# A change to a kernel

A Trainium2 kernel in raw Bass. Each change is traced through the code before it is run; then its result is given, and at the end why.

## The inputs

From the reference program:

~~~python
kernel_name = 'mk_prb_d1_jaxref_r4_0ad9c4'
_drawn_inputs = setup_inputs
def setup_inputs(seed: int=0):
    np.random.seed(seed)
    _w = jnp.asarray
    def _L0_attn_setup():
        import jax, jax.numpy as jnp
        import numpy as np
        NUM_HEADS = 16
        PHI = 1.6180339887
        STRIDE = 4
        LOCAL = 8
        def _strided_allowed(S):
            i = jnp.arange(S)[:, None]
            j = jnp.arange(S)[None, :]
            return (j % STRIDE == 0) | (jnp.abs(i - j) <= LOCAL)
        key = jax.random.key(seed)
        ks = jax.random.split(key, 6)
        B, S, H = (2, 512, 256)
        scale = H ** (-0.5)
        x = jax.random.normal(ks[0], (B, S, H), jnp.float32)
        q_w = jax.random.normal(ks[1], (H, H), jnp.float32) * scale
        k_w = jax.random.normal(ks[2], (H, H), jnp.float32) * scale
        v_w = jax.random.normal(ks[3], (H, H), jnp.float32) * scale
        o_w = jax.random.normal(ks[4], (H, H), jnp.float32) * scale
        o_b = jax.random.normal(ks[5], (H,), jnp.float32) * 0.01
        unity_scale = jnp.asarray(PHI, jnp.float32)
        return {'x': x, 'q_w': q_w, 'k_w': k_w, 'v_w': v_w, 'o_w': o_w, 'o_b': o_b, 'unity_scale': unity_scale}
    _L0_attn_in = _L0_attn_setup()
    def _L0_ffn_setup():
        import jax, jax.numpy as jnp
        import numpy as np
        FP8_MAX = 448.0
        key = jax.random.key(seed)
        k_x, k_w, k_b = jax.random.split(key, 3)
        B, S, IN, OUT = (4, 2048, 256, 256)
        x = jax.random.normal(k_x, (B, S, IN), dtype=jnp.float32)
        w_fp32 = jax.random.normal(k_w, (OUT, IN), dtype=jnp.float32)
        weight_fp8 = w_fp32.astype(jnp.float8_e4m3fn).astype(jnp.float32)
        bias = jax.random.normal(k_b, (OUT,), dtype=jnp.float32)
        input_scale = jnp.ones((1,), dtype=jnp.float32)
        weight_scale = jnp.ones((1,), dtype=jnp.float32)
        return {'x': x, 'weight_fp8': weight_fp8, 'bias': bias, 'input_scale': input_scale, 'weight_scale': weight_scale}
    _L0_ffn_in = _L0_ffn_setup()
    _d = {'L0_attn_x': _L0_attn_in['x'], 'L0_attn_q_w': _L0_attn_in['q_w'], 'L0_attn_k_w': _L0_attn_in['k_w'], 'L0_attn_v_w': _L0_attn_in['v_w'], 'L0_attn_o_w': _L0_attn_in['o_w'], 'L0_attn_o_b': _L0_attn_in['o_b'], 'L0_attn_unity_scale': _L0_attn_in['unity_scale'], 'L0_ffn_weight_fp8': _L0_ffn_in['weight_fp8'], 'L0_ffn_bias': _L0_ffn_in['bias'], 'L0_ffn_input_scale': _L0_ffn_in['input_scale'], 'L0_ffn_weight_scale': _L0_ffn_in['weight_scale']}
    _x0 = _d['L0_attn_x']
    _d['L0_attn_x'] = jax.random.normal(jax.random.fold_in(jax.random.key(seed), 1), (4, 2048, 256), dtype=_x0.dtype)
    del _x0
    return _d
def setup_inputs(seed=0):
    import zlib
    import numpy as np
    out = dict(_drawn_inputs(seed))
    spreads = {}
    factors = {'L0_attn_q_w': 8.0,
     'L0_attn_k_w': 8.0,
     'L0_attn_v_w': 8.0,
     'L0_attn_o_w': 8.0,
     'L0_attn_o_b': 200.0,
     'L0_ffn_bias': 3.561}
    for name, (base, spread) in spreads.items():
        noise = np.random.default_rng([zlib.crc32(name.encode()), seed]).standard_normal(out[name].shape)
        drawn = base * np.exp(spread * noise) if base else spread * noise
        out[name] = jnp.asarray(drawn.astype(out[name].dtype))
    for name, factor in factors.items():
        out[name] = (out[name] * factor).astype(out[name].dtype)
    return out
~~~

## The kernel

This version passes the check below. Parts that the changes do not touch are left out, as marked.

~~~python
from contextlib import ExitStack
import concourse.bass as bass
from concourse import mybir
F32 = mybir.dt.float32
BF16 = mybir.dt.bfloat16
F16 = mybir.dt.float16
I32 = mybir.dt.int32
ALU = mybir.AluOpType
ACT = mybir.ActivationFunctionType
AX_X = mybir.AxisListType.X
B, S, H = 4, 2048, 256
NH, D = 16, 16
P = 128
KC = H // P
CH = 512
TT = CH // P
CPB = S // CH
G, HG = 4, 4
NIT = B * G
STEPS = NIT * CPB
STRIDE, LOCAL = 4, 8
NS = S // STRIDE
WIN = (P + 2 * LOCAL) // STRIDE * (STRIDE - 1)
WSTEP = P // STRIDE * (STRIDE - 1)
WPAD = LOCAL // STRIDE * (STRIDE - 1)
PARTS = 3
KR = 6 * D
KM = KR + PARTS
UNIT = NS + WIN
KTAIL = 32
QSLOTS = 4
K_PARTS = (0, 1, 2, 0, 1, 0)
Q_PARTS = (0, 0, 0, 1, 1, 2)
VW = 2 * D
EPS = 1e-5
FP8_MAX = 448.0
FP8_MIN_NORMAL = 2.0 ** -6
ROUND = 1.5 * 2.0 ** 20
BIG = 1e30
MASKS = 3
def chunks(eng, body):
    for n in range(-1, 3):
        body(0, n)
    with eng.Fori(0, B - 2) as j:
        for n in range(3, 3 + CPB):
            body(j, n)
    for n in range(B * CPB - CPB - 1, B * CPB):
        body(0, n)
def load_k(eng, dram, k_op, loaded, it, rows=range(len(K_PARTS))):
# ... lines 50 to 57 left out
def part_project(nc, io, dram, keep):
    with ExitStack() as ctx:
        def sb(name, shape, dt=F32):
            return ctx.enter_context(nc.sbuf_tensor(name, shape, dt))
        def sem(name):
            return ctx.enter_context(nc.semaphore(name))
        ps = ctx.enter_context(nc.psum_tensor("ps_project", [P, 8, CH], F32))
# ... lines 65 to 96 left out
        rest_loaded = sem("rest_loaded")
        masks_ready = sem("masks_ready")
        ones_set = sem("first_ones_set")
# ... lines 100 to 130 left out
        base = keep["base"].rearrange("p (c t) f -> p c (t f)", t=TT)
        x_in = keep["base"].rearrange("p (c t) f -> p c t f", t=TT)
        spare = keep["base"].rearrange("p t f -> p (t f)")[:, (B - 1) * S // P * H:]
        key_mask_f = spare[:, 0:MASKS * CH].rearrange("p (m n) -> p m n", m=MASKS)
        max_mask_f = spare[:, MASKS * CH:MASKS * (CH + UNIT)].rearrange("p (m n) -> p m n", m=MASKS)
        zeros = spare[0:NIT, -LOCAL * HG * VW // 2:]
        block = ctx.enter_context(nc.Block())
        def half(j, n):
            return CPB // 2 * j + n // 2
        @block.sync
        def _(sp):
            sp.dma_start(x_in[:, 0], x_rows[0]).then_inc(x_loaded[0], 16)
            sp.dma_start(unity[:, 0:1], io["unity"].partition_broadcast(P)).then_inc(unity_loaded, 16)
            sp.dma_start(scales[:, 0:1], io["input_scale"].partition_broadcast(P)).then_inc(scales_loaded, 16)
            sp.dma_start(scales[:, 1:2], io["weight_scale"].partition_broadcast(P)).then_inc(scales_loaded, 16)
            sp.dma_start(bias[:], io["ffn_bias"].partition_broadcast(P)).then_inc(scales_loaded, 16)
            sp.dma_start(bias_o[:], io["o_b"].partition_broadcast(P)).then_inc(scales_loaded, 16)
            sp.dma_start(keep["ident"][:], io["ident"]).then_inc(ident_loaded, 16)
            sp.dma_start(x_in[:, 1], x_rows[1]).then_inc(x_loaded[1], 16)
            sp.dma_start(wq[:], io["q_w"].rearrange("(k p) f -> p k f", p=P)).then_inc(wq_loaded, 16)
            for w, name in ((wk, "k_w"), (wv, "v_w")):
                sp.dma_start(w[:], io[name].rearrange("(k p) f -> p k f", p=P)).then_inc(w_loaded, 16)
            sp.dma_start(w8[:], io["w8T"].rearrange("(k p) f -> p k f", p=P)).then_inc(w8_loaded, 16)
            sp.dma_start(max_mask_f, io["max_mask"].rearrange("m p n -> p m n")).then_inc(rest_loaded, 16)
            sp.dma_start(key_mask_f, io["key_mask"].rearrange("m p n -> p m n")).then_inc(rest_loaded, 16)
            sp.dma_start(keep["wo"][:], io["o_w"].rearrange("(k p) f -> p k f", p=P)).then_inc(rest_loaded, 16)
            sp.wait_ge(zeros_set, 1)
            for edge in (0, LOCAL + S):
                for half_edge in range(2):
                    rows = slice(edge + half_edge * LOCAL // 2, edge + (half_edge + 1) * LOCAL // 2)
                    sp.dma_start(dram["v"][:, rows, :].rearrange("i t w -> i (t w)"), zeros).then_inc(pads_stored, 16)
            def body(j, n):
                c = CPB * j + n
                if not (isinstance(c, int) and c + 3 > B * CPB - 1):
                    sp.wait_ge(xn_ready, c + 2)
                    if isinstance(c, int) and c == 2:
                        sp.wait_ge(masks_ready, 3)
                        sp.wait_ge(pads_stored, 16 * 4)
                    sp.dma_start(x_in[:, c + 3], x_rows[c + 3]).then_inc(x_loaded[(n + 1) % 2], 16)
                if isinstance(c, int) and c < 0:
                    return
                b4, cq, k = (j + n // CPB) * G, n % CPB, n % 2
                pair = (j + n // CPB) * KC
                ns = CH // STRIDE
                for w, part in ((0, 0), (0, 1), (1, 0), (0, 2), (1, 1), (None, None), (1, 2)):
                    if w is None:
                        sp.wait_ge(v_copied, c + 1)
                        for t in range(TT):
                            row = LOCAL + cq * CH + t * P
                            sp.dma_start(dram["v"][bass.ds(b4, G), row:row + P, :].rearrange("g p w -> p g w"),
                                         v_sb[:, k, t].rearrange("p (g h) w -> p g (h w)", g=G)).then_inc(v_stored[k], 16)
                        continue
                    sp.wait_ge((hi_ready, mid_ready, lo_ready)[part], 2 * c + w + 1)
                    spans = [(cq * ns, 0, ns), (NS + cq * (CH - ns), ns, CH)] if w else [(cq * CH, 0, CH)]
                    pairs = dram["qk"][w][part].rearrange("(m u) r s -> m (u r) s", u=2)
                    for to, a, e in spans:
                        sp.dma_start(
                            pairs[bass.ds(pair, KC), :, to:to + e - a].rearrange("m r s -> r m s"),
                            qk_parts[:, k, w, part, :, a:e]).then_inc(qk_stored[k], 16)
                if isinstance(c, int) and c == B * CPB - CPB:
                    for par in range(2):
                        sp.wait_ge(qk_stored[par], 16 * 9 * half(j, n))
                    load_k(sp, dram, keep["k_op"], keep["k_loaded"][0], 0)
                    load_q(sp, dram, keep["q_op"], keep["q_loaded"][0], 0, 0, 0)
            chunks(sp, body)
            sp.wait_ge(pads_stored, 16 * 4)
            for k in range(2):
                sp.wait_ge(qk_stored[k], 16 * 9 * B * CPB // 2)
                sp.wait_ge(v_stored[k], 16 * TT * B * CPB // 2)
        @block.gpsimd
        def _(pool):
            nc.gpsimd.memset(zeros, 0.0).then_inc(zeros_set, 1)
            nc.gpsimd.memset(v_sb[:, 0, :, :, D:VW], 1.0).then_inc(v_set, 1)
            nc.gpsimd.memset(v_sb[:, 1, :, :, D:VW], 1.0).then_inc(v_set, 1)
            def body(j, n):
                c = CPB * j + n
                k = n % 2
                if isinstance(c, int) and c < 0:
                    return
                pool.wait_ge(power_ready, c + 1)
                if not (isinstance(c, int) and c < 1):
                    pool.wait_ge(f_ready, c)
                    pool.wait_ge(lo_ready, 2 * c)
                nc.gpsimd.tensor_tensor(quant[:], quant[:], power[:], ALU.add).then_inc(sum_ready, 1)
                pool.wait_ge(sum_ready, c + 1)
                pool.wait_ge(hi_ready, 2 * c + 1)
                nc.gpsimd.tensor_tensor(y8[:, k], quant[:], power[:], ALU.subtract).then_inc(y8_ready, 1)
                if isinstance(c, int) and c == 1:
                    pool.wait_ge(y8_ready, 2)
                    nc.gpsimd.memset(keep["k_op"][KR:KM, 0:HG * S], -1.0).then_inc(ones_set, 1)
                    pool.wait_ge(ones_set, 1)
                if isinstance(c, int) and c == 0:
                    pool.wait_ge(rest_loaded, 16 * 3)
                    nc.gpsimd.tensor_copy(keep["max_mask"][:], max_mask_f).then_inc(masks_ready, 1)
                    nc.gpsimd.tensor_copy(keep["key_mask"][:], key_mask_f).then_inc(masks_ready, 1)
                    nc.gpsimd.tensor_copy(keep["ident_bf"][:], keep["ident"][:]).then_inc(masks_ready, 1)
                    pool.wait_ge(masks_ready, 3)
                    pool.wait_ge(pads_stored, 16 * 4)
            chunks(pool, body)
        @block.scalar
# ... lines 231 to 236 left out
            def body(j, n):
                c = CPB * j + n
                k = n % 2
                main = not (isinstance(c, int) and c < 0)
                ahead = not (isinstance(c, int) and c + 1 > B * CPB - 1)
                if main:
                    act.wait_ge(q_ready, c + 1)
                    if not (isinstance(c, int) and c < 2):
                        act.wait_ge(qk_stored[k], 16 * 9 * half(j, n))
                    nc.scalar.activation(qk_parts[:, k, 0, 0], ps_q, ACT.Copy).then_inc(hi_ready, 1)
                if ahead:
                    act.wait_ge(t_ready, c + 2)
                    if not (isinstance(c, int) and c < 1):
                        act.wait_ge(v_ready, c)
                        act.wait_ge(scaled_ready, c)
                    nc.scalar.activation(xnT[:, (n + 1) % 2], ps_t, ACT.Copy).then_inc(xnT_ready, 1)
                if main:
                    act.wait_ge(rest_ready, 2 * c + 1)
                    nc.scalar.activation(qk_parts[:, k, 0, 1], rest[:, 0], ACT.Copy).then_inc(mid_ready, 1)
                if ahead:
                    if not main:
                        act.wait_ge(bias_ready, 4)
                    else:
                        act.wait_ge(y8_ready, c + 1)
                    act.wait_ge(xnT_ready, c + 2)
                    nc.scalar.activation(quant[:], xnT[:, (n + 1) % 2], ACT.Copy,
                                         scale=scales[:, 2:3]).then_inc(scaled_ready, 1)
                deviation(j, n, 2)
                if main:
                    act.wait_ge(k_ready, c + 1)
                    nc.scalar.activation(qk_parts[:, k, 1, 0], ps_k, ACT.Copy).then_inc(hi_ready, 1)
                    act.wait_ge(rest_ready, 2 * c + 2)
                    nc.scalar.activation(qk_parts[:, k, 1, 1], rest[:, 1], ACT.Copy).then_inc(mid_ready, 1)
                    act.wait_ge(v_ready, c + 1)
                    if isinstance(c, int) and c == 0:
                        act.wait_ge(v_set, 2)
                    if not (isinstance(c, int) and c < 2):
                        act.wait_ge(v_stored[k], 16 * TT * half(j, n))
                    nc.scalar.activation(
                        v_sb[:, k].rearrange("p t h w -> p (t h) w")[:, :, 0:D],
                        ps_v.rearrange("p a (t w) -> p (a t) w", w=D), ACT.Copy).then_inc(v_copied, 1)
# ... lines 278 to 362 left out
            def body(j, n):
                c, k = CPB * j + n, n % 2
                main = not (isinstance(c, int) and c < 0)
                if main and not (isinstance(c, int) and c < 1):
                    add_linear(c - 1)
                row_stats(j, n + 2)
                if main:
                    cut(c, k, 0)
                variance(j, n + 2)
                fp8_power(j, n + 1)
                if isinstance(c, int) and c == -1:
                    prepare_linear()
                deviation(j, n + 2)
                if main:
                    cut(c, k, 1)
                    low_part(c, k, 0)
                normalise(j, n + 2)
                if main:
                    low_part(c, k, 1)
# ... lines 382 to 461 left out
ROUNDS = NS // P + 1
ENTRIES = ROUNDS * HG + 1
S_BANKS = 3
OUTS = 3
FIRST, LAST = -2, STEPS + 2
def entries(s):
    out = []
    for r in range(ROUNDS - 1):
        if r == 1 and -1 <= s and s + 1 < STEPS:
            out.append(("negmax",))
        if 0 <= s < STEPS:
            out += [("far", r, h) for h in range(HG // 2)]
            out += [("near", h) for h in range(HG) if max(h, 1) == r]
            out += [("far", r, h) for h in range(HG // 2, HG)]
    return out
def part_attend(nc, dram, keep, out):
    class Step:
        def __init__(self, j, n):
            self.j, self.n = j, n
        def at(self, d=0):
            return 2 * CPB * self.j + self.n + d
        def exists(self, d=0):
            return not isinstance(self.at(d), int) or 0 <= self.at(d) < STEPS
        def queries(self, d=0):
            return (self.n + d) % CPB
        def slot(self, d=0):
            return (self.n + d) % QSLOTS
        def iteration(self, d=0):
            return 2 * self.j + (self.n + d) // CPB
        def parity(self, d=0):
            return (self.n + d) // CPB % 2
        def half_iteration(self, d=0):
            return self.j + (self.n + d) // CPB // 2
        def entries(self):
            return entries(self.n)
# ... lines 497 to 500 left out
        def entry(self, kind, d=0):
            return self.begun(d) + entries(self.n + d).index(kind) + 1
        def bank(self, kind):
            return (1 + self.entries().index(kind)) % S_BANKS if self.n >= 0 else 0
# ... lines 505 to 517 left out
    with ExitStack() as ctx:
        def sb(name, shape, dt=F32):
            return ctx.enter_context(nc.sbuf_tensor(name, shape, dt))
        def sem(name):
            return ctx.enter_context(nc.semaphore(name))
        ps = ctx.enter_context(nc.psum_tensor("ps_attend", [P, 8, CH], F32))
        ps_s = [ps[:, i] for i in range(S_BANKS)]
        ps_u = [ps[:, S_BANKS + 2 * i:S_BANKS + 2 * i + 2].rearrange("p a k -> p (a k)") for i in range(2)]
        ps_o = ps[:, S_BANKS + 4]
        q_op = keep["q_op"]
        k_op = [keep["k_op"], sb("k_op1", [P, HG * S + KTAIL], BF16)]
# ... lines 529 to 534 left out
        negmax = sb("negmax", [P, 2, PARTS, HG, TT], BF16)
        negmax_rows = sb("negmax_rows", [PARTS * HG * TT, 2, P], BF16)
# ... lines 537 to 539 left out
        tails_set = sem("tails_set")
        ones_set = sem("ones_set")
# ... lines 542 to 549 left out
        u_used = sem("u_used")
        peak_chain = sem("peak_chain")
        negmax_ready = sem("negmax_ready")
        negmax_stored = sem("negmax_stored")
        negmax_loaded = sem("negmax_loaded")
        sums_stored = sem("sums_stored")
        sums_loaded = sem("sums_loaded")
# ... lines 557 to 570 left out
        def load_heads(eng, b, n, i):
            rows = dram["attn"][bass.ds(b * G + 2 * i, 2), :, n * CH:(n + 1) * CH].rearrange(
                "g (h r) s -> (g h) r s", r=VW)
            eng.dma_start(heads[:, n, i], rows[:, 0:D]).then_inc(heads_loaded[n], 16)
        block = ctx.enter_context(nc.Block())
        def window(h, tile):
            return h * S + NS - WPAD + WSTEP * tile
        @block.gpsimd
        def _(pool):
            for par in range(2):
                nc.gpsimd.memset(k_op[par][:, HG * S:], 0.0).then_inc(tails_set, 1)
            pool.wait_ge(tails_set, 2)
            nc.gpsimd.memset(k_op[1][KR:KM, 0:HG * S], -1.0).then_inc(ones_set, 1)
            pool.wait_ge(ones_set, 1)
            def add_bias(c):
                rows = base[:, c].rearrange("p (t f) -> p t f", t=TT)
                nc.gpsimd.tensor_tensor(rows, rows, keep["bias"][:].unsqueeze(1).broadcast_to([P, TT, H]),
                                        ALU.add).then_inc(bias_added, 1)
            def body(st):
                if st.exists(-3):
                    rows = out_rows[:, (st.n - 3) % OUTS]
                    pool.wait_ge(negmax_ready, min(st.at(1), STEPS))
                    pool.wait_ge(shares_loaded, 16 * st.at(-2))
                    nc.gpsimd.tensor_tensor(rows, rows, share_rows[:], ALU.mult).then_inc(attn_ready, 1)
                if st.exists(2):
                    if st.exists(-3):
                        pool.wait_ge(attn_ready, st.at(-2))
                    pool.wait_ge(u_used, st.units() + HG * TT)
                    done, parts, top = 3 * st.at(2), negmax[:, st.n % 2], peak[:, st.n % 2]
                    nc.gpsimd.tensor_copy(parts[:, 0], top).then_inc(peak_chain, 1)
                    pool.wait_ge(peak_chain, done + 1)
                    nc.gpsimd.tensor_tensor(peak_rest[:], top, parts[:, 0], ALU.subtract).then_inc(peak_chain, 1)
                    pool.wait_ge(peak_chain, done + 2)
                    nc.gpsimd.tensor_copy(parts[:, 1], peak_rest[:]).then_inc(peak_chain, 1)
                    pool.wait_ge(peak_chain, done + 3)
                    nc.gpsimd.tensor_tensor(parts[:, 2], peak_rest[:], parts[:, 1],
                                            ALU.subtract).then_inc(negmax_ready, 1)
                if st.exists() and st.n % G == 1:
                    add_bias(st.n // G)
            unrolled(body)
        @block.sync
        def _(sp):
            def load_v(it, par, windows=range(-1, STRIDE - 1)):
                v = dram["v"][it]
                for r in windows:
# ... lines 616 to 618 left out
                    else:
                        to = v_op[par][r:WIN:STRIDE - 1, NS // P:, :]
                        src = bass.AP(tensor=v.tensor, offset=v.offset + (1 + r) * HG * VW,
                                      ap=[[STRIDE * HG * VW, WIN // 3], [P * HG * VW, S // P], [1, HG * VW]])
                    sp.dma_start(to, src).then_inc(v_loaded[par], 16)
            load_v(0, 0)
            def load_piece(st, piece):
                place, it, par = st.queries(), st.iteration(CPB), st.parity(CPB)
                if not st.exists() or not st.exists(CPB - place):
                    return
# ... lines 629 to 637 left out
            def body(st):
                if st.n >= 1:
                    sp.wait_ge(s_ready, st.begun())
                if st.exists(3):
                    load_q(sp, dram, q_op, q_loaded[st.slot(3)], st.iteration(3), st.queries(3), st.slot(3))
                elif st.at(3) < STEPS + CPB:
                    if st.at(3) == STEPS:
                        for k in range(OUTS):
                            sp.wait_ge(attn_stored[k], 16 * len(range(k, G * CPB, OUTS)))
                    for i in range(KC):
                        load_heads(sp, 0, st.slot(3), i)
                load_piece(st, 0)
                if st.exists(-3):
                    sp.wait_ge(attn_ready, st.at(-2))
                    cols = slice(st.queries(-3) * CH, (st.queries(-3) + 1) * CH)
                    sp.dma_start(dram["attn"][st.iteration(-3), :, cols], out_rows[:, (st.n - 3) % OUTS]
                                 ).then_inc(attn_stored[(st.n - 3) % OUTS], 16)
                if st.exists(-2):
                    sp.wait_ge(shares_ready, st.at(-1))
                    sp.dma_start(dram["shares"].rearrange("h (p w) -> (h p) w", w=HG * CH // P), shares[:]
                                 ).then_inc(shares_stored, 16)
                if st.exists(-1):
                    sp.wait_ge(out_copied, st.at())
                    sp.dma_start(dram["sums"], out_rows[D::VW, (st.n - 1) % OUTS]).then_inc(sums_stored, 16)
                load_piece(st, 1)
                if st.exists(-2):
                    sp.wait_ge(shares_stored, 16 * st.at(-1))
                    sp.dma_start(share_rows[:], dram["shares"].unsqueeze(1).broadcast_to([HG, VW, CH])
                                 ).then_inc(shares_loaded, 16)
                if st.exists(-1):
                    sp.wait_ge(sums_stored, 16 * st.at())
                    sp.dma_start(sums[:], dram["sums"].rearrange("h (p w) -> (h p) w", w=HG * CH // P)
                                 ).then_inc(sums_loaded, 16)
# ... lines 671 to 677 left out
        def _(act):
            def copy_out(st):
                act.wait_ge(pv_done, ROUNDS * st.at())
                if st.exists(-1 - OUTS):
                    act.wait_ge(attn_stored[(st.n - 1) % OUTS], 16 * ((st.n - 1) // OUTS))
                nc.scalar.activation(out_rows[:, (st.n - 1) % OUTS], ps_o, ACT.Copy).then_inc(out_copied, 1)
            def store_negmax(st):
                par = st.n % 2
                act.wait_ge(s_used, st.entry(("negmax",)))
                act.dma_start(dram["negmax"][par].rearrange("a (k q) -> (a k) q", q=P),
                              negmax_rows[:, par]).then_inc(negmax_stored, 16)
            def load_negmax(st):
                act.wait_ge(negmax_stored, 16 * st.at(2))
                act.dma_start(q_op[KR:KM, st.slot(1)].rearrange("a h s -> a (h s)"),
                              dram["negmax"][st.n % 2]).then_inc(negmax_loaded, 16)
            def body(st):
                todo = st.entries()
                for kind in todo:
                    act.wait_ge(s_ready, st.entry(kind))
                    if kind[0] == "negmax":
                        if st.n >= 1:
                            act.wait_ge(negmax_stored, 16 * st.at())
                        ins = nc.scalar.activation(negmax_rows[:, st.n % 2],
                                                   ps_s[st.bank(kind)][0:PARTS * HG * TT, 0:P], ACT.Copy)
                    elif kind[0] == "far":
                        r, h = kind[1:]
                        if h == 0 and st.n >= 1:
                            act.wait_ge(pv_done, ROUNDS * st.at(-1) + r + 1)
                        ins = nc.scalar.activation(probs[:, r, h], ps_s[st.bank(kind)], ACT.Exp)
                    else:
                        h = kind[1]
                        if h == 0 and st.n >= 1:
                            act.wait_ge(pv_done, ROUNDS * st.at())
                        ins = nc.scalar.activation(probs[0:WIN, ROUNDS - 1, h], ps_s[st.bank(kind)][0:WIN], ACT.Exp)
                    ins.then_inc(s_used, 1)
                    if kind == ("far", 1, 1) and st.n >= 1:
                        copy_out(st)
                    if ("negmax",) in todo:
                        if kind == ("far", 1, 1) or st.n == -1:
                            store_negmax(st)
                        if kind == ("far", 2, 1) or st.n == -1:
                            load_negmax(st)
                if st.n == STEPS:
                    copy_out(st)
            unrolled(body)
# ... lines 723 to 737 left out
        def _(dve):
            def body(st):
                def turn_sums():
                    dve.wait_ge(sums_loaded, 16 * st.at(-1))
                    if st.exists(-3):
                        dve.wait_ge(shares_stored, 16 * st.at(-2))
                    nc.vector.reciprocal(shares[:], sums[:]).then_inc(shares_ready, 1)
                if st.exists(-2) and not st.exists(2):
                    turn_sums()
                for i in range(HG * TT if st.exists(2) else 0):
                    if i == HG and st.exists(-2):
                        turn_sums()
                    tile, h = i // HG, i % HG
                    mask = {0: 0, S // P - 1: 2}.get(st.queries(2) * TT + tile, 1)
                    dve.wait_ge(u_ready, st.units() + i + 1)
                    nc.vector.tensor_tensor_reduce(masked[:, i % 2], ps_u[i % 2][:, 0:UNIT], keep["max_mask"][:, mask], 1.0,
                                                   -3e38, ALU.add, ALU.max,
                                                   peak[:, st.n % 2, h, tile:tile + 1]).then_inc(u_used, 1)
            unrolled(body)
            dve.wait_ge(bias_added, B * CPB)
            with dve.Fori(0, B) as j:
                for n in range(CPB):
                    c = CPB * j + n
                    dve.wait_ge(y_ready, c + 1)
                    nc.vector.tensor_tensor(base[:, c], ps_y[n].rearrange("p a f -> p (a f)"), base[:, c],
                                            ALU.add).then_inc(total_ready, 1)
        @block.tensor
        def _(pe):
            def score(st, kind):
                q, k, bank = q_op[0:KM, st.slot()], k_op[st.parity()], ps_s[st.bank(kind)]
                if kind == ("far", 0, 0):
                    pe.wait_ge(negmax_loaded, 16 * st.at(1))
                    if st.n == 1:
                        pe.wait_ge(ones_set, 1)
                if not (st.n <= 0 and st.entry(kind) <= S_BANKS):
                    pe.wait_ge(s_used, st.entry(kind) - S_BANKS)
                if kind[0] == "negmax":
                    pe.wait_ge(negmax_ready, st.at(2))
                    parts = negmax[:, (st.n + 1) % 2].rearrange("p a h t -> p (a h t)")
                    ins = nc.tensor.matmul(bank[0:PARTS * HG * TT, 0:P], parts, keep["ident_bf"][:], start=True, stop=True)
                elif kind[0] == "far":
                    r, h = kind[1:]
                    ins = nc.tensor.matmul(bank, k[0:KM, h * S + r * P:h * S + (r + 1) * P], q[:, h],
                                           start=True, stop=True)
                else:
                    h = kind[1]
                    mask = {0: 0, CPB - 1: 2}.get(st.queries(), 1)
                    nc.tensor.matmul(bank, keep["ident_bf"][:], keep["key_mask"][:, mask], start=True, stop=False)
                    for t in range(TT):
                        at = window(h, st.queries() * TT + t)
                        ins = nc.tensor.matmul(bank[:, t * P:(t + 1) * P], k[0:KM, at:at + P],
                                               q[:, h, t * P:(t + 1) * P], start=False, stop=(t == TT - 1))
                ins.then_inc(s_ready, 1)
            def unit(st, tile, h):
                i = tile * HG + h
                q, k = q_op[0:KR, st.slot(2)], k_op[st.parity(2)]
                if i == 0:
                    pe.wait_ge(q_loaded[st.slot(2)], 16 * len(Q_PARTS) * (st.iteration(2) + 1))
                    if st.queries(2) == 0:
                        pe.wait_ge(k_loaded[st.parity(2)], 16 * len(K_PARTS) * (st.half_iteration(2) + 1))
                if i >= 2 or st.n > FIRST:
                    pe.wait_ge(u_used, st.units() + i - 1)
                at = window(h, st.queries(2) * TT + tile)
                cols = q[:, h, tile * P:(tile + 1) * P]
                nc.tensor.matmul(ps_u[i % 2][:, 0:NS], cols, k[0:KR, h * S:h * S + NS], start=True, stop=True)
                nc.tensor.matmul(ps_u[i % 2][:, NS:UNIT], cols, k[0:KR, at:at + WIN],
                                 start=True, stop=True).then_inc(u_ready, 1)
            def weigh(st, d, r):
                v = v_op[st.parity(d)]
                if r == 0:
                    if st.queries(d) == 0:
                        pe.wait_ge(v_loaded[st.parity(d)], 64 * (st.half_iteration(d) + 1))
                    if st.n + d >= 1:
                        pe.wait_ge(out_copied, st.at(d))
                if r < ROUNDS - 1:
                    pe.wait_ge(s_used, st.entry(("far", r, HG - 1), d))
                    for h in range(HG):
                        ins = nc.tensor.matmul(ps_o[h * VW:(h + 1) * VW], v[:, r, h * VW:(h + 1) * VW], probs[:, r, h],
                                               start=(r == 0), stop=False)
                else:
                    pe.wait_ge(s_used, st.entry(("near", HG - 1), d))
                    for t in range(TT):
                        tile = NS // P + st.queries(d) * TT + t
                        for h in range(HG):
                            ins = nc.tensor.matmul(ps_o[h * VW:(h + 1) * VW, t * P:(t + 1) * P],
                                                   v[0:WIN, tile, h * VW:(h + 1) * VW],
                                                   probs[0:WIN, r, h, t * P:(t + 1) * P],
                                                   start=False, stop=(t == TT - 1))
                ins.then_inc(pv_done, 1)
            def body(st):
                for r in range(ROUNDS - 1):
                    if ("negmax",) in st.entries() and r == 1:
                        score(st, ("negmax",))
                    for h in range(HG):
                        if st.exists(2):
                            unit(st, r, h)
                        if st.exists():
                            score(st, ("far", r, h))
                        if r == 0 and h % 2 == 1 and st.exists(-1):
                            weigh(st, -1, ROUNDS - 2 + h // 2)
                        if h == HG // 2 - 1 and st.exists():
                            for kind in [("near", n) for n in range(HG) if max(n, 1) == r]:
                                score(st, kind)
                    if r >= 1 and st.exists():
                        weigh(st, 0, r - 1)
            def project(j, n):
                c = CPB * j + n
                pe.wait_ge(heads_loaded[n], 16 * KC * (j + 1))
                if not isinstance(c, int):
                    pe.wait_ge(total_ready, c - CPB + 1)
                elif n == 0:
                    pe.wait_ge(s_used, ENTRIES * STEPS)
                    pe.wait_ge(u_used, HG * TT * STEPS)
                    pe.wait_ge(out_copied, STEPS)
                for t in range(TT):
                    for i in range(KC):
# ... lines 854 to 864 left out
def build(nc, io, out):
    dram = {
        "qk": [nc.dram_tensor(f"{n}_parts_dram", [PARTS, NIT, HG * D, S], BF16).ap() for n in "qk"],
        "v": nc.dram_tensor("v_dram", [NIT, LOCAL + S + LOCAL, HG * VW], F32).ap(),
        "attn": nc.dram_tensor("attn_dram", [NIT, HG * VW, S], F32).ap(),
        "sums": nc.dram_tensor("sums_dram", [HG, CH], F32).ap(),
        "shares": nc.dram_tensor("shares_dram", [HG, CH], F32).ap(),
        "negmax": nc.dram_tensor("negmax_dram", [2, PARTS, HG * CH], BF16).ap(),
    }
    with ExitStack() as ctx:
        def sb(name, shape, dt=F32):
            return ctx.enter_context(nc.sbuf_tensor(name, shape, dt))
        keep = {
            "ident": sb("ident", [P, P]),
            "ident_bf": sb("ident_bf", [P, P], BF16),
            "max_mask": sb("max_mask", [P, MASKS, UNIT], BF16),
            "key_mask": sb("key_mask", [P, MASKS, CH], BF16),
            "base": sb("base", [P, B * S // P, H]),
            "bias": sb("bias", [P, H]),
            "q_op": sb("q_op", [P, QSLOTS, HG, CH], BF16),
            "k_op": sb("k_op0", [P, HG * S + KTAIL], BF16),
            "q_loaded": [ctx.enter_context(nc.semaphore(f"q_loaded{i}")) for i in range(QSLOTS)],
            "k_loaded": [ctx.enter_context(nc.semaphore(f"k_loaded{i}")) for i in range(2)],
            "wo": sb("wo", [P, KC, H]),
        }
        part_project(nc, io, dram, keep)
        part_attend(nc, dram, keep, out)
def kernel(L0_attn_x, L0_attn_q_w, L0_attn_k_w, L0_attn_v_w, L0_attn_o_w, L0_attn_o_b, L0_attn_unity_scale,
           L0_ffn_weight_fp8, L0_ffn_bias, L0_ffn_input_scale, L0_ffn_weight_scale):
    import numpy as np
# ... lines 895 to 899 left out
    near = np.abs(rel[:, None] - q[None, :]) <= LOCAL
    seen = np.stack([np.stack([near] * TT, 1)] * MASKS)
    seen[0, :, 0] &= (rel >= 0)[:, None]
    seen[MASKS - 1, :, TT - 1] &= (rel < P)[:, None]
    key_mask = np.zeros((MASKS, P, CH), np.float32)
    key_mask[:, :WIN] = np.where(seen, np.float32(0), np.float32(-BIG)).reshape(MASKS, WIN, CH)
    max_mask = np.zeros((MASKS, P, UNIT), np.float32)
    for m, tile in enumerate((0, 1, TT - 1)):
        max_mask[m, :, NS:] = np.where(seen[m, :, tile].T, np.float32(0), np.float32(-BIG))
    def columns(w):
        w = np.asarray(w).reshape(H, KC, G // KC, HG, D)
        return np.ascontiguousarray(w.transpose(0, 1, 2, 4, 3)).reshape(H, H)
    arrays = {
# ... lines 913 to 922 left out
        "weight_scale": np.asarray(L0_ffn_weight_scale),
        "ident": np.eye(P, dtype=np.float32),
        "max_mask": np.ascontiguousarray(max_mask),
        "key_mask": np.ascontiguousarray(key_mask),
    }
    nc = bacc.Bacc("TRN2", target_bir_lowering=False, num_devices=1)
    io = {n: nc.dram_tensor(f"in_{n}", a.shape, mybir.dt.from_np(a.dtype), kind="ExternalInput").ap()
          for n, a in arrays.items()}
    out = nc.dram_tensor("out", [B, S, H], F32, kind="ExternalOutput").ap()
# ... lines 932 to 935 left out
~~~

## The check

Each version is built for the chip and then run in the instruction-level simulator with its race detector on. The run must end, and the outputs must be finite and agree with the reference within bounds. A version can fail by a data race, a semaphore race, a deadlock, NaN or inf, wrong values, a read of memory that it has not written, or a refusal by the build. The simulator fills memory that was never written with NaN and refuses most reads of bytes that still belong to an earlier tile.

## Change 1, to the kernel above

~~~diff
--- before.py
+++ after.py
@@ -33,10 +33,11 @@
 Q_PARTS = (0, 0, 0, 1, 1, 2)
 VW = 2 * D
 EPS = 1e-5
+BANDS = ((1, 18), (6, 6), (21, 5))
 FP8_MAX = 448.0
 FP8_MIN_NORMAL = 2.0 ** -6
 ROUND = 1.5 * 2.0 ** 20
-BIG = 1e30
+BIG = 2.0 ** 100
 MASKS = 3
 def chunks(eng, body):
     for n in range(-1, 3):
@@ -131,8 +132,7 @@
         base = keep["base"].rearrange("p (c t) f -> p c (t f)", t=TT)
         x_in = keep["base"].rearrange("p (c t) f -> p c t f", t=TT)
         spare = keep["base"].rearrange("p t f -> p (t f)")[:, (B - 1) * S // P * H:]
-        key_mask_f = spare[:, 0:MASKS * CH].rearrange("p (m n) -> p m n", m=MASKS)
-        max_mask_f = spare[:, MASKS * CH:MASKS * (CH + UNIT)].rearrange("p (m n) -> p m n", m=MASKS)
+        max_mask_f = spare[:, 0:MASKS * UNIT].rearrange("p (m n) -> p m n", m=MASKS)
         zeros = spare[0:NIT, -LOCAL * HG * VW // 2:]
         block = ctx.enter_context(nc.Block())
         def half(j, n):
@@ -152,7 +152,10 @@
                 sp.dma_start(w[:], io[name].rearrange("(k p) f -> p k f", p=P)).then_inc(w_loaded, 16)
             sp.dma_start(w8[:], io["w8T"].rearrange("(k p) f -> p k f", p=P)).then_inc(w8_loaded, 16)
             sp.dma_start(max_mask_f, io["max_mask"].rearrange("m p n -> p m n")).then_inc(rest_loaded, 16)
-            sp.dma_start(key_mask_f, io["key_mask"].rearrange("m p n -> p m n")).then_inc(rest_loaded, 16)
+            sp.dma_start(keep["k_op"][KM:P], io["near_k"].bitcast(BF16)).then_inc(keep["bands_loaded"], 16)
+            for slot in range(QSLOTS):
+                sp.dma_start(keep["q_op"][KM:P, slot], io["near_q"].bitcast(BF16)[:, slot * CH:(slot + 1) * CH].unsqueeze(1)
+                             .broadcast_to([P - KM, HG, CH])).then_inc(keep["bands_loaded"], 16)
             sp.dma_start(keep["wo"][:], io["o_w"].rearrange("(k p) f -> p k f", p=P)).then_inc(rest_loaded, 16)
             sp.wait_ge(zeros_set, 1)
             for edge in (0, LOCAL + S):
@@ -164,7 +167,7 @@
                 if not (isinstance(c, int) and c + 3 > B * CPB - 1):
                     sp.wait_ge(xn_ready, c + 2)
                     if isinstance(c, int) and c == 2:
-                        sp.wait_ge(masks_ready, 3)
+                        sp.wait_ge(masks_ready, 2)
                         sp.wait_ge(pads_stored, 16 * 4)
                     sp.dma_start(x_in[:, c + 3], x_rows[c + 3]).then_inc(x_loaded[(n + 1) % 2], 16)
                 if isinstance(c, int) and c < 0:
@@ -217,14 +220,13 @@
                 nc.gpsimd.tensor_tensor(y8[:, k], quant[:], power[:], ALU.subtract).then_inc(y8_ready, 1)
                 if isinstance(c, int) and c == 1:
                     pool.wait_ge(y8_ready, 2)
-                    nc.gpsimd.memset(keep["k_op"][KR:KM, 0:HG * S], -1.0).then_inc(ones_set, 1)
+                    nc.gpsimd.memset(keep["k_op"][KR:KM], -1.0).then_inc(ones_set, 1)
                     pool.wait_ge(ones_set, 1)
                 if isinstance(c, int) and c == 0:
-                    pool.wait_ge(rest_loaded, 16 * 3)
+                    pool.wait_ge(rest_loaded, 16 * 2)
                     nc.gpsimd.tensor_copy(keep["max_mask"][:], max_mask_f).then_inc(masks_ready, 1)
-                    nc.gpsimd.tensor_copy(keep["key_mask"][:], key_mask_f).then_inc(masks_ready, 1)
                     nc.gpsimd.tensor_copy(keep["ident_bf"][:], keep["ident"][:]).then_inc(masks_ready, 1)
-                    pool.wait_ge(masks_ready, 3)
+                    pool.wait_ge(masks_ready, 2)
                     pool.wait_ge(pads_stored, 16 * 4)
             chunks(pool, body)
         @block.scalar
@@ -464,17 +466,17 @@
 S_BANKS = 3
 OUTS = 3
 FIRST, LAST = -2, STEPS + 2
+SCORES = (
+    ("far", 0, 0), ("far", 0, 1), ("far", 0, 2), ("negmax",), ("far", 0, 3),
+    ("far", 1, 0), ("far", 1, 1), ("near", 0), ("far", 1, 2), ("far", 1, 3),
+    ("near", 1), ("far", 2, 0), ("far", 2, 1), ("far", 2, 2), ("near", 2),
+    ("near", 3), ("far", 2, 3), ("far", 3, 0), ("far", 3, 1), ("far", 3, 2),
+    ("far", 3, 3),
+)
 def entries(s):
-    out = []
-    for r in range(ROUNDS - 1):
-        if r == 1 and -1 <= s and s + 1 < STEPS:
-            out.append(("negmax",))
-        if 0 <= s < STEPS:
-            out += [("far", r, h) for h in range(HG // 2)]
-            out += [("near", h) for h in range(HG) if max(h, 1) == r]
-            out += [("far", r, h) for h in range(HG // 2, HG)]
-    return out
-def part_attend(nc, dram, keep, out):
+    return [kind for kind in SCORES
+            if (-1 <= s and s + 1 < STEPS if kind == ("negmax",) else 0 <= s < STEPS)]
+def part_attend(nc, io, dram, keep, out):
     class Step:
         def __init__(self, j, n):
             self.j, self.n = j, n
@@ -550,7 +552,6 @@
         u_used = sem("u_used")
         peak_chain = sem("peak_chain")
         negmax_ready = sem("negmax_ready")
-        negmax_stored = sem("negmax_stored")
         negmax_loaded = sem("negmax_loaded")
         sums_stored = sem("sums_stored")
         sums_loaded = sem("sums_loaded")
@@ -578,9 +579,9 @@
         @block.gpsimd
         def _(pool):
             for par in range(2):
-                nc.gpsimd.memset(k_op[par][:, HG * S:], 0.0).then_inc(tails_set, 1)
+                nc.gpsimd.memset(k_op[par][0:KR, HG * S:], 0.0).then_inc(tails_set, 1)
             pool.wait_ge(tails_set, 2)
-            nc.gpsimd.memset(k_op[1][KR:KM, 0:HG * S], -1.0).then_inc(ones_set, 1)
+            nc.gpsimd.memset(k_op[1][KR:KM], -1.0).then_inc(ones_set, 1)
             pool.wait_ge(ones_set, 1)
             def add_bias(c):
                 rows = base[:, c].rearrange("p (t f) -> p t f", t=TT)
@@ -622,6 +623,7 @@
                                       ap=[[STRIDE * HG * VW, WIN // 3], [P * HG * VW, S // P], [1, HG * VW]])
                     sp.dma_start(to, src).then_inc(v_loaded[par], 16)
             load_v(0, 0)
+            sp.dma_start(k_op[1][KM:P], io["near_k"].bitcast(BF16)).then_inc(keep["bands_loaded"], 16)
             def load_piece(st, piece):
                 place, it, par = st.queries(), st.iteration(CPB), st.parity(CPB)
                 if not st.exists() or not st.exists(CPB - place):
@@ -681,22 +683,17 @@
                 if st.exists(-1 - OUTS):
                     act.wait_ge(attn_stored[(st.n - 1) % OUTS], 16 * ((st.n - 1) // OUTS))
                 nc.scalar.activation(out_rows[:, (st.n - 1) % OUTS], ps_o, ACT.Copy).then_inc(out_copied, 1)
-            def store_negmax(st):
-                par = st.n % 2
+            def move_negmax(st):
                 act.wait_ge(s_used, st.entry(("negmax",)))
-                act.dma_start(dram["negmax"][par].rearrange("a (k q) -> (a k) q", q=P),
-                              negmax_rows[:, par]).then_inc(negmax_stored, 16)
-            def load_negmax(st):
-                act.wait_ge(negmax_stored, 16 * st.at(2))
-                act.dma_start(q_op[KR:KM, st.slot(1)].rearrange("a h s -> a (h s)"),
-                              dram["negmax"][st.n % 2]).then_inc(negmax_loaded, 16)
+                act.dma_start(q_op[KR:KM, st.slot(1)].rearrange("a h (t q) -> a (h t) q", q=P),
+                              negmax_rows[:, st.n % 2]).then_inc(negmax_loaded, 16)
             def body(st):
                 todo = st.entries()
                 for kind in todo:
                     act.wait_ge(s_ready, st.entry(kind))
                     if kind[0] == "negmax":
                         if st.n >= 1:
-                            act.wait_ge(negmax_stored, 16 * st.at())
+                            act.wait_ge(negmax_loaded, 16 * st.at())
                         ins = nc.scalar.activation(negmax_rows[:, st.n % 2],
                                                    ps_s[st.bank(kind)][0:PARTS * HG * TT, 0:P], ACT.Copy)
                     elif kind[0] == "far":
@@ -713,10 +710,8 @@
                     if kind == ("far", 1, 1) and st.n >= 1:
                         copy_out(st)
                     if ("negmax",) in todo:
-                        if kind == ("far", 1, 1) or st.n == -1:
-                            store_negmax(st)
-                        if kind == ("far", 2, 1) or st.n == -1:
-                            load_negmax(st)
+                        if kind == ("far", 0, 3) or st.n == -1:
+                            move_negmax(st)
                 if st.n == STEPS:
                     copy_out(st)
             unrolled(body)
@@ -764,9 +759,11 @@
         @block.tensor
         def _(pe):
             def score(st, kind):
-                q, k, bank = q_op[0:KM, st.slot()], k_op[st.parity()], ps_s[st.bank(kind)]
+                q, k, bank = q_op[:, st.slot()], k_op[st.parity()], ps_s[st.bank(kind)]
                 if kind == ("far", 0, 0):
                     pe.wait_ge(negmax_loaded, 16 * st.at(1))
+                    if st.n == 0:
+                        pe.wait_ge(keep["bands_loaded"], 16 * (QSLOTS + 2))
                     if st.n == 1:
                         pe.wait_ge(ones_set, 1)
                 if not (st.n <= 0 and st.entry(kind) <= S_BANKS):
@@ -777,16 +774,14 @@
                     ins = nc.tensor.matmul(bank[0:PARTS * HG * TT, 0:P], parts, keep["ident_bf"][:], start=True, stop=True)
                 elif kind[0] == "far":
                     r, h = kind[1:]
-                    ins = nc.tensor.matmul(bank, k[0:KM, h * S + r * P:h * S + (r + 1) * P], q[:, h],
+                    ins = nc.tensor.matmul(bank, k[0:KM, h * S + r * P:h * S + (r + 1) * P], q[0:KM, h],
                                            start=True, stop=True)
                 else:
                     h = kind[1]
-                    mask = {0: 0, CPB - 1: 2}.get(st.queries(), 1)
-                    nc.tensor.matmul(bank, keep["ident_bf"][:], keep["key_mask"][:, mask], start=True, stop=False)
                     for t in range(TT):
                         at = window(h, st.queries() * TT + t)
-                        ins = nc.tensor.matmul(bank[:, t * P:(t + 1) * P], k[0:KM, at:at + P],
-                                               q[:, h, t * P:(t + 1) * P], start=False, stop=(t == TT - 1))
+                        ins = nc.tensor.matmul(bank[0:WIN, t * P:(t + 1) * P], k[:, at:at + WIN],
+                                               q[:, h, t * P:(t + 1) * P], start=True, stop=True)
                 ins.then_inc(s_ready, 1)
             def unit(st, tile, h):
                 i = tile * HG + h
@@ -825,21 +820,66 @@
                                                    start=False, stop=(t == TT - 1))
                 ins.then_inc(pv_done, 1)
             def body(st):
-                for r in range(ROUNDS - 1):
-                    if ("negmax",) in st.entries() and r == 1:
+                def ahead(i):
+                    if st.exists(2):
+                        unit(st, i // HG, i % HG)
+                def far(r, h):
+                    if st.exists():
+                        score(st, ("far", r, h))
+                def near(h):
+                    if st.exists():
+                        score(st, ("near", h))
+                def maxima():
+                    if ("negmax",) in st.entries():
                         score(st, ("negmax",))
-                    for h in range(HG):
-                        if st.exists(2):
-                            unit(st, r, h)
-                        if st.exists():
-                            score(st, ("far", r, h))
-                        if r == 0 and h % 2 == 1 and st.exists(-1):
-                            weigh(st, -1, ROUNDS - 2 + h // 2)
-                        if h == HG // 2 - 1 and st.exists():
-                            for kind in [("near", n) for n in range(HG) if max(n, 1) == r]:
-                                score(st, kind)
-                    if r >= 1 and st.exists():
-                        weigh(st, 0, r - 1)
+                def weigh_last(r):
+                    if st.exists(-1):
+                        weigh(st, -1, r)
+                def weigh_own(r):
+                    if st.exists():
+                        weigh(st, 0, r)
+                far(0, 0)
+                ahead(0)
+                ahead(1)
+                far(0, 1)
+                far(0, 2)
+                weigh_last(3)
+                ahead(2)
+                maxima()
+                ahead(3)
+                far(0, 3)
+                far(1, 0)
+                far(1, 1)
+                ahead(4)
+                weigh_last(4)
+                ahead(5)
+                near(0)
+                ahead(6)
+                far(1, 2)
+                far(1, 3)
+                ahead(7)
+                near(1)
+                ahead(8)
+                far(2, 0)
+                far(2, 1)
+                ahead(9)
+                weigh_own(0)
+                ahead(10)
+                far(2, 2)
+                near(2)
+                ahead(11)
+                near(3)
+                ahead(12)
+                far(2, 3)
+                far(3, 0)
+                ahead(13)
+                weigh_own(1)
+                ahead(14)
+                far(3, 1)
+                far(3, 2)
+                far(3, 3)
+                ahead(15)
+                weigh_own(2)
             def project(j, n):
                 c = CPB * j + n
                 pe.wait_ge(heads_loaded[n], 16 * KC * (j + 1))
@@ -869,7 +909,6 @@
         "attn": nc.dram_tensor("attn_dram", [NIT, HG * VW, S], F32).ap(),
         "sums": nc.dram_tensor("sums_dram", [HG, CH], F32).ap(),
         "shares": nc.dram_tensor("shares_dram", [HG, CH], F32).ap(),
-        "negmax": nc.dram_tensor("negmax_dram", [2, PARTS, HG * CH], BF16).ap(),
     }
     with ExitStack() as ctx:
         def sb(name, shape, dt=F32):
@@ -878,17 +917,17 @@
             "ident": sb("ident", [P, P]),
             "ident_bf": sb("ident_bf", [P, P], BF16),
             "max_mask": sb("max_mask", [P, MASKS, UNIT], BF16),
-            "key_mask": sb("key_mask", [P, MASKS, CH], BF16),
             "base": sb("base", [P, B * S // P, H]),
             "bias": sb("bias", [P, H]),
             "q_op": sb("q_op", [P, QSLOTS, HG, CH], BF16),
             "k_op": sb("k_op0", [P, HG * S + KTAIL], BF16),
             "q_loaded": [ctx.enter_context(nc.semaphore(f"q_loaded{i}")) for i in range(QSLOTS)],
             "k_loaded": [ctx.enter_context(nc.semaphore(f"k_loaded{i}")) for i in range(2)],
+            "bands_loaded": ctx.enter_context(nc.semaphore("bands_loaded")),
             "wo": sb("wo", [P, KC, H]),
         }
         part_project(nc, io, dram, keep)
-        part_attend(nc, dram, keep, out)
+        part_attend(nc, io, dram, keep, out)
 def kernel(L0_attn_x, L0_attn_q_w, L0_attn_k_w, L0_attn_v_w, L0_attn_o_w, L0_attn_o_b, L0_attn_unity_scale,
            L0_ffn_weight_fp8, L0_ffn_bias, L0_ffn_input_scale, L0_ffn_weight_scale):
     import numpy as np
@@ -901,11 +940,21 @@
     seen = np.stack([np.stack([near] * TT, 1)] * MASKS)
     seen[0, :, 0] &= (rel >= 0)[:, None]
     seen[MASKS - 1, :, TT - 1] &= (rel < P)[:, None]
-    key_mask = np.zeros((MASKS, P, CH), np.float32)
-    key_mask[:, :WIN] = np.where(seen, np.float32(0), np.float32(-BIG)).reshape(MASKS, WIN, CH)
     max_mask = np.zeros((MASKS, P, UNIT), np.float32)
     for m, tile in enumerate((0, 1, TT - 1)):
         max_mask[m, :, NS:] = np.where(seen[m, :, tile].T, np.float32(0), np.float32(-BIG))
+    place = np.arange(-WPAD, S - NS + WPAD)
+    rows = np.concatenate([np.arange(n)[:, None] == place // size % n for size, n in BANDS])
+    close = np.abs(STRIDE * (place // 3) + 1 + place % 3 - np.arange(S)[:, None]) <= LOCAL
+    near_q = np.where(rows.astype(int) @ close.T.astype(int), np.float32(0), np.float32(-BIG))
+    near_k = np.zeros((P - KM, HG * S + KTAIL), np.float32)
+    for h in range(HG):
+        near_k[:, h * S + NS:(h + 1) * S] = rows[:, WPAD:-WPAD]
+        near_k[:, h * S + NS - WPAD:h * S + NS] = 1
+    for h in range(HG + 1):
+        near_k[:, h * S:h * S + WPAD] = 1
+    def bf16_bits(a):
+        return np.ascontiguousarray(a.astype(np.float32).view(np.uint32) >> 16).astype(np.uint16)
     def columns(w):
         w = np.asarray(w).reshape(H, KC, G // KC, HG, D)
         return np.ascontiguousarray(w.transpose(0, 1, 2, 4, 3)).reshape(H, H)
@@ -923,7 +972,8 @@
         "weight_scale": np.asarray(L0_ffn_weight_scale),
         "ident": np.eye(P, dtype=np.float32),
         "max_mask": np.ascontiguousarray(max_mask),
-        "key_mask": np.ascontiguousarray(key_mask),
+        "near_q": bf16_bits(near_q),
+        "near_k": bf16_bits(near_k),
     }
     nc = bacc.Bacc("TRN2", target_bir_lowering=False, num_devices=1)
     io = {n: nc.dram_tensor(f"in_{n}", a.shape, mybir.dt.from_np(a.dtype), kind="ExternalInput").ap()
~~~

### Trace

1. The diff, in order.
 - Constants: `BANDS` is new and `BIG` becomes 2^100.
 - Part 1 staging: `key_mask_f` goes and `max_mask_f` moves to `spare[:, 0:1860]`.
 - Part 1 loads: one DMA into `k_op[KM:P]` and four into `q_op[KM:P, slot]`, all on `bands_loaded`.
 - Part 1 counts: `masks_ready` 3 to 2, `rest_loaded` 48 to 32.
 - The -1 memsets widen over the tail, and the tail memsets narrow to rows 0:KR.
 - `SCORES` replaces the generated order of `entries`.
 - The negmax bounce through DRAM becomes one SBUF-to-SBUF DMA, and `negmax_stored` goes.
 - `near` scores use all 128 rows with no mask matmul.
 - The PE body is written out by hand.
 - Host arrays `near_q` and `near_k` replace `key_mask`.

2. Sizes. KR=96, KM=99, P-KM=29, and 18+6+5=29 band rows. NS=512, WIN=108, WSTEP=96, WPAD=6, UNIT=620. `place` has 1548 entries, `rows` is [29,1548], `close` is [2048,1548], `near_q` is [29,2048]. `rows[:, WPAD:-WPAD]` has 1536 columns, which equals S-NS. `near_k` is [29,8224], the width of `k_op`. The shapes agree.

3. Can the bands admit a key that is not close? A close key sets three rows, and each of them is 0 in `near_q`, so its mask is 0. A query's 17 positions hold at most 13 non-stride places, so place mod 18 identifies one x in that range, and a false key would be x+18m.
 - m odd moves three blocks of 6. Thirteen places touch three of the six blocks, so band 2 misses.
 - m=2, with x=21c+r: r<6 lands in block c+1, but the range then reaches only r+12≤17. r≥6 lands in c+2, out of reach.
 - m=4 (72=63+9): c+3, or c+4≡c-1 when r≥12, and then r-12≥0 never enters c-1.
 - m=-2: c-2, or c-1 when r≥15, out of reach. m=-4: c+1 when r<9, where r+12<21, else c+2.
 - m=±6 is 108 places, but a window holds 108, so the largest difference is 107.
 No alias remains.

4. Window edges. Tile 0 of head h starts at h·2048+506. Columns 506..511 carry 1 in all 29 rows, and a query has at most 13+3+2=18 zero rows, so at least 11 rows give -2^100. Tile 15 of head 3 starts at 6144+506+1440=8090 and ends at 8198. Columns 8192..8197 are set by `for h in range(HG + 1)`. The sum is at most 29·2^100 in magnitude, finite in fp32, and 2^100 survives the `>> 16` exactly. Exp gives 0.

5. Are all 128 rows of both operands written before `near` reads them? Rows 0:96 come from the loads, as before. Rows 96:99 of K come from the memsets, now over the tail too; in Q they come from the negmax DMA. Rows 99:128 come from the bands. `pe.wait_ge(keep["bands_loaded"], 16 * (QSLOTS + 2))` needs 96; the increments are 1+4 in part 1 and 1 for `k_op[1]`, so 6·16=96. It asks for the full total, so partial completions cannot satisfy it. Slot and query index are both n%4, so the band columns match the chunk.

6. The tails. The first read of columns past 8192 is by units with `st.queries(2)==3`, at st.n=1. `far(0, 0)` of that step comes first and waits `ones_set`, which the pool raises after `tails_set` 2. `k_op[1]` is first read by units at st.n=2. Rows 96:99 of the `k_op[0]` tail are written in part 1 at c==1. Partition starts 0 and 96 serve the pool; start 99 is used only by DMA.

7. Part 1 counts. `rest_loaded` gets max_mask and wo, 32. `masks_ready` gets two copies, 2. `max_mask_f` ends at 1860 of 4096 and `zeros` starts at 3584. Chunks 12 and up overwrite the spare only after the c==2 wait. Lines 65-130 and 231-362 are partly out, so another waiter there cannot be checked.

8. Does the PE order equal `SCORES`? PE: f00 f01 f02 neg f03 f10 f11 n0 f12 f13 n1 f20 f21 f22 n2 n3 f23 f30 f31 f32 f33. `SCORES` reads the same, 21 entries = ENTRIES. Since 21 mod 3 = 0, `(1 + index) % S_BANKS` continues across steps. At step 0: negmax(-1) bank 0, f00 bank 1, f01 bank 2, f02 (entry 4) bank 0 after s_used 1. Without negmax the last step has 20, and the total is 1+21(STEPS-1)+20=21·STEPS, matching the final wait. `begun` is left out, but the counts per step are unchanged.

9. Four matmuls with `start=True` in one bank: `first_mm` clears bits, not data (the Trainium skill, PSUM page), each covers its own 128 columns, and none accumulates later. The reader takes `[0:WIN]`, exactly what was written.

10. Deadlock between PE and ACT, middle step s. weigh_last(3) needs s_used of f33 of s-1, already issued. ACT `copy_out` after f11 needs pv_done 5s; weigh_last(4) follows f11 on PE and waits only for near 3 of s-1. ACT near 0 needs 5s, and PE issues weigh_last(4) before near(0). weigh_own(0) needs out_copied s, which ACT gives after f11. f30 needs 5(s-1)+4, given by weigh_last(3). Own 1 and 2 need f13 and f23, both issued earlier. No cycle.

11. maxima at s waits negmax_ready s+2, from pool step s-1, which needs the 16 units of s-1 and shares_loaded 16(s-3) from SP step s-2. Nothing in step s is required. The pool rewrites that negmax slot in step s+1 only after all units of s+1, which follow maxima on PE. At s=-1 the wait is 1, from pool step -2.

12. `negmax_loaded`. The load of step t brings 16(t+2). f00 at s waits 16(s+1), the load of s-1. Reuse of `negmax_rows` at s waits 16s, the load of s-2. Can two loads in flight mix? The load of s-1 is issued after s_ready of f03 at s-1, which follows f00's wait for the load of s-2. Only one is in flight.

13. The new DMA: destination [3,16,128] within partitions 96..98, source [48,128]. Source row a·16+h·4+t is row-major (a, h·TT+t), so the order agrees. Both sides hold 6144 bf16 elements, and neither written pattern steps partitions outside dim 0. The ranks differ, but `load_heads` and the `share_rows` load also pair a 2-D SBUF side with a 3-D side. The target rows `KR:KM` of slot(1) were last read at s-3.

14. Slot reuse by `load_q` waits s_ready up to `begun`, and f33 is still the last score. On SP, `load_heads` takes slots under that same wait, whatever storage `heads` has. `load_piece` is partly left out, and its waits are not visible. Units 0..15 appear once each in order, so the u_ready/u_used arithmetic holds. SBUF loses 3072 bytes of `key_mask` per partition and gains none.

15. No fault follows from the printed lines. The riskiest new access is the full-height `k[:, at:at + WIN]` against `q_op[:, slot]`, closed by the `bands_loaded` wait of 96 and the widened -1 memsets. Remaining doubt lies in the unequal-rank SBUF-to-SBUF DMA and the hidden waits. The forecast is a pass.

Verdict before the run: it passes the check (chance of passing: 84 in 100).

### Result

The version passed the check. It also gave the right result on a Trainium2 chip.

## Why change 1 passed

A near version failed with a data race:

~~~text
RaceCondition: Single-core race (core 0)
WRITE(k_op1) without proper synchronization with prior op WRITE(k_op1) which is Pool instruction #45, but this WRITE is only synchronized with Pool instructions through #43. The current op is SDMA packets on HWDGE queue of SP (qSPDynamicHW) engines 0 (#261 on engine 0).
Prior Instruction I-2600 :  PL Memset out=[dt.bfloat16@k_op1_set+8192:[[8224, 128], [1, 32]]] mode=Const constant=0  update:S[tails_set]++1
[cut]
~~~

From that version to this one:

~~~diff
--- before.py
+++ after.py
@@ -221,5 +221,5 @@
                 if isinstance(c, int) and c == 1:
                     pool.wait_ge(y8_ready, 2)
-                    nc.gpsimd.memset(keep["k_op"][KR:KM, 0:HG * S], -1.0).then_inc(ones_set, 1)
+                    nc.gpsimd.memset(keep["k_op"][KR:KM], -1.0).then_inc(ones_set, 1)
                     pool.wait_ge(ones_set, 1)
                 if isinstance(c, int) and c == 0:
@@ -580,7 +580,7 @@
         def _(pool):
             for par in range(2):
-                nc.gpsimd.memset(k_op[par][:, HG * S:], 0.0).then_inc(tails_set, 1)
+                nc.gpsimd.memset(k_op[par][0:KR, HG * S:], 0.0).then_inc(tails_set, 1)
             pool.wait_ge(tails_set, 2)
-            nc.gpsimd.memset(k_op[1][KR:KM, 0:HG * S], -1.0).then_inc(ones_set, 1)
+            nc.gpsimd.memset(k_op[1][KR:KM], -1.0).then_inc(ones_set, 1)
             pool.wait_ge(ones_set, 1)
             def add_bias(c):
~~~

In the near version two writers meet in the tail columns of `k_op[1]`. SP's `sp.dma_start(k_op[1][KM:P], io["near_k"].bitcast(BF16))` writes rows 99..127 over all 8224 columns, and no printed wait orders it after the pool's tail memsets. In the near version the pool's `memset(k_op[par][:, HG * S:], 0.0)` wrote columns 8192..8223 on all 128 partitions.

The message names that pair: I-2600, a memset at `+8192` over 128 partitions updating `tails_set`, against an HWDGE packet of SP ordered only through Pool #43, not #45.

The passing version narrows the memset to `[0:KR, HG * S:]`. The -1 memset `k_op[1][KR:KM]` takes rows 96..98 including the tail, so rows 0..95, 96..98 and 99..127 each have one writer there. The same narrowing keeps par 0 from clearing the tail bands that part 1 loaded into `k_op[0]`; the widened part 1 memset writes its rows 96..98.

Before the change the full-height memset was safe beside these rows because no band DMA existed. The deciding rule comes from the message: overlapping writes need an order. Whether this race would alter the output on a chip was not run; the overlap holds only mask rows for columns past the last key, where the V pad rows are stored as zeros.

The trace in hindsight. The forecast was right. Step 5 gave the row ownership (0:96, 96:99, 99:128), and step 6 placed the tail writes before their reads. Neither asked whether a pool memset and the unwaited band DMA write the same tail bytes, the risk shown by the near version. Step 1 recorded the narrowing without drawing that conclusion.

The recounts hold: 96 for `bands_loaded`, 21 entries per step, 8090 to 8198 for the last window.

The pass settles, for the check, step 15's doubt over the DMA of unequal ranks and the hidden waits. Steps 7 and 14 rested partly on left-out lines.

To carry over. When a constant is moved into spare partitions of a buffer by DMA, list every older memset of that buffer by row and column range, tails included, and check that each byte has one writer or a wait between its writers.
